# A change to a kernel

A Trainium2 kernel in Tile for eight cores. Each change is traced through the code before it is run; then its result is given, and at the end why.

## The inputs

From the reference program:

~~~python
kernel_name = 'mk_adaln_d1_jaxref_r8_272dc4'
~~~

The reference program's inputs, by name, type and shape, before any split over the cores:

~~~text
L0_attn_x: bfloat16 [8, 256, 256]
L0_attn_rms1_w: bfloat16 [256]
L0_attn_rms2_w: bfloat16 [256]
L0_attn_Wq: bfloat16 [256, 1536]
L0_attn_Wk: bfloat16 [256, 1536]
L0_attn_Wv: bfloat16 [256, 3072]
L0_attn_Wa: bfloat16 [256, 32]
L0_attn_Wb: bfloat16 [256, 32]
L0_attn_Wg: bfloat16 [256, 3072]
L0_attn_dt_bias: bfloat16 [32]
L0_attn_A_log: bfloat16 [32]
L0_attn_conv_q_w: bfloat16 [1536, 4]
L0_attn_conv_k_w: bfloat16 [1536, 4]
L0_attn_conv_v_w: bfloat16 [3072, 4]
L0_attn_gnorm_w: bfloat16 [96]
L0_attn_Wo: bfloat16 [3072, 256]
L0_attn_W1: bfloat16 [256, 704]
L0_attn_W3: bfloat16 [256, 704]
L0_attn_W2: bfloat16 [704, 256]
L0_ffn_gate_w: bfloat16 [256, 8]
L0_ffn_w1: bfloat16 [8, 256, 128]
L0_ffn_b1: bfloat16 [8, 128]
L0_ffn_w2: bfloat16 [8, 128, 256]
L0_ffn_b2: bfloat16 [8, 256]
L0_ffn_shared_w1: bfloat16 [256, 256]
L0_ffn_shared_b1: bfloat16 [256]
L0_ffn_shared_w2: bfloat16 [256, 256]
L0_ffn_shared_b2: bfloat16 [256]
L0_c: bfloat16 [8, 256]
L0_wmod: bfloat16 [256, 1536]
~~~

## The kernel

This version passes the check below. Parts that the changes do not touch are left out, as marked.

~~~python
from contextlib import ExitStack
from concourse import bass, mybir
F32 = mybir.dt.float32
BF = mybir.dt.bfloat16
I32 = mybir.dt.int32
AF = mybir.ActivationFunctionType
ALU = mybir.AluOpType
AX = mybir.AxisListType
CORES = ("core_a", "core_b", "hbm")
T, D = 256, 256
H, DK, DV = 32, 48, 96
NG, GH = 8, 4
INTER = 704
RMS_EPS = 1e-5
L2_EPS = 1e-6
LN_EPS = 1e-5
# ... lines 17 to 21 left out
def kernel(tc, ins, outs):
    nc = tc.nc
    out = outs[0][:, :, :]
    ins = {k: v[tuple(slice(None) for _ in v.shape)] for k, v in ins.items()}
    es = ExitStack()
    with es:
        const = es.enter_context(tc.tile_pool(name="const", bufs=1))
        work = es.enter_context(tc.tile_pool(name="work", bufs=2))
        grp = es.enter_context(tc.tile_pool(name="grp", bufs=1))
# ... lines 31 to 33 left out
def _body(tc, nc, ins, out, const, work, grp, rot, psum):
    NOSYNC = mybir.DependencyInfo(mybir.DependencyClass.NoSync, mybir.DependencyReason.DATA)
    V, S, G, PE = nc.vector, nc.scalar, nc.gpsimd, nc.tensor
    class Bank:
        def __init__(self, shape, dtype=F32, tag="d", bufs=4):
            self.t = psum.tile(shape, dtype, name="ps_" + tag, tag=tag, bufs=bufs)
            self.last = None
        def mm(self, o, lhsT, rhs, start=True, stop=True):
            i = PE.matmul(o, lhsT=lhsT, rhs=rhs, start=start, stop=stop, skip_group_check=True)
            self._chain(i)
        def tr(self, o, in_, ident):
            self._chain(PE.transpose(o, in_, ident))
        def _chain(self, i):
            if self.last is not None:
                tc.add_manual_dep(i.ins, self.last, NOSYNC, reason="bank order")
            self.last = i.ins.name
    def rsqrt(x, n, tag, e=None):
        e = e or V
        y = work.tile([128, n], F32, name=tag + "y", tag=f"rsy{n}{tag}")
        t = work.tile([128, n], F32, name=tag + "t", tag=f"rst{n}{tag}")
        e.tensor_scalar(y[:].bitcast(I32), x.bitcast(I32), -0.5, 1597463007.0, ALU.mult, ALU.add)
        for it in range(2):
            if e is V:
                e.tensor_tensor(t[:], x, y[:], ALU.mult)
                e.scalar_tensor_tensor(t[:], t[:], -0.5, y[:], ALU.mult, ALU.mult)
                e.scalar_tensor_tensor(x if it == 1 else y[:], t[:], 1.5, y[:], ALU.add, ALU.mult)
            else:
                e.tensor_tensor(t[:], x, y[:], ALU.mult)
                e.tensor_tensor(t[:], t[:], y[:], ALU.mult)
                e.tensor_scalar(t[:], t[:], -0.5, 1.5, ALU.mult, ALU.add)
                e.tensor_tensor(x if it == 1 else y[:], t[:], y[:], ALU.mult)
    def bc(ap, shape):
        return ap.to_broadcast(shape)
    xt = const.tile([128, 2, 256], BF, name="xt")
    xt_d = ins["L0_attn_x"][0].rearrange("(a p) d -> p a d", p=128)
    wmod = grp.tile([128, 2, 1536], BF, name="wmod", tag="wmod", bufs=1)
    wmod_d = ins["L0_wmod"].rearrange("(k p) n -> p k n", p=128)
    ct = const.tile([128, 2], BF, name="ct")
# ... lines 72 to 91 stand in the diff
    wg_d = ins["L0_attn_Wg"].rearrange("(k p) n -> p k n", p=128)
    def group_weights(g):
        wqk = grp.tile([128, 2, 2, 2, 2, 64], BF, name="wqk", bufs=3)
        wv = grp.tile([128, 2, 384], BF, name="wv", bufs=3)
        wg = grp.tile([128, 2, 384], BF, name="wg", bufs=3)
        V.memset(wqk[:, :, :, :, :, 48:64], 0.0)
        for w, src in enumerate((wk_d, wq_d)):
            for k in range(2):
                nc.sync.dma_start(out=wqk[:, k, w, :, :, 0:48], in_=src[:, k, g * 192:(g + 1) * 192].rearrange("p (h r c) -> p h r c", r=2, c=DK))
        nc.sync.dma_start(out=wv[:], in_=wv_d[:, :, g * 384:(g + 1) * 384])
        nc.sync.dma_start(out=wg[:], in_=wg_d[:, :, g * 384:(g + 1) * 384])
        return wqk, wv, wg
    ones = const.tile([128, 128], BF, name="ones")
    V.memset(ones[:], 1.0)
    ident = const.tile([128, 128], BF, name="ident")
    G.affine_select(out=ident[:], in_=ones[:], pattern=[[1, 128]], compare_op=ALU.is_equal, fill=0.0, base=0, channel_multiplier=-1)
    dsel = const.tile([96, 32], BF, name="dsel")
# ... lines 109 to 115 stand in the diff
    cs = work.tile([128, 2], F32, name="cs")
    V.tensor_tensor(cs[:], cth[:], ct[:], ALU.mult)
    csb = const.tile([128, 2, 128], BF, name="csb")
    V.tensor_copy(out=csb[:], in_=bc(cs[:].unsqueeze(2), [128, 2, 128]))
    mod = const.tile([128, 6, 256], F32, name="mod")
    ea = work.tile([128, 32], F32, name="ea")
    S.activation(ea[:], alog[:], AF.Exp)
    def mod_part(i):
        b = Bank([128, 512])
        for k in range(2):
            b.mm(b.t[:], csb[:, k], wmod[:, k, i * 512:(i + 1) * 512], start=k == 0, stop=k == 1)
        V.tensor_copy(out=mod[:, 2 * i:2 * i + 2], in_=b.t[:].rearrange("p (a d) -> p a d", a=2))
    def one_plus(i):
        V.tensor_scalar(mod[:, i], mod[:, i], 1.0, None, ALU.add)
    def clamp(i):
        both = work.tile([128, 2, 256], F32, name="clamp", tag="h2", bufs=1)
        a, s = both[:, 0], both[:, 1]
        V.scalar_tensor_tensor(a, mod[:, i], -1.0, mod[:, i], ALU.mult, ALU.max)
        V.tensor_scalar(a, a, 0.25, None, ALU.max)
        V.tensor_scalar(s, mod[:, i], 0.0, 2.0, ALU.is_ge, ALU.mult)
        V.tensor_scalar(s, s, -1.0, None, ALU.add)
# ... lines 137 to 180 stand in the diff
    V.tensor_copy(out=rms1f[:], in_=rms1[:])
    transposed(hT, hr, rms1f)
    triu = const.tile([128, 128], BF, name="triu")
    G.affine_select(out=triu[:], in_=ones[:], pattern=[[1, 128]], compare_op=ALU.is_ge, fill=0.0, base=0, channel_multiplier=-1)
    sfx = const.tile([128, 128], BF, name="sfx")
    G.affine_select(out=sfx[:], in_=ones[:], pattern=[[-1, 128]], compare_op=ALU.is_ge, fill=0.0, base=-1, channel_multiplier=1)
    blk1 = const.tile([128, 2], BF, name="blk1")
# ... lines 188 to 196 stand in the diff
    cps = Bank([128, 2, 4, 16], BF)
    cwqk = const.tile([128, 16, 2, 4], BF, name="cwqk")
    V.memset(cwqk[:], 0.0)
    for w in range(2):
        for r in range(2):
            v = cwqk_in[:, w, r].rearrange("h (c k) -> h c k", k=4)
            for k in range(4):
                cps.tr(cps.t[r * 64:r * 64 + 48, w, k], v[:, :, k], ident[0:16, 0:16])
    for r in range(2):
        V.tensor_copy(out=cwqk[r * 64:r * 64 + 48], in_=cps.t[r * 64:r * 64 + 48].rearrange("p w k h -> p h w k"))
    cps = Bank([128, 4, 24], BF)
    cwv = const.tile([128, 24, 4], BF, name="cwv")
    v = cwv_in[:].rearrange("i (c k) -> i c k", k=4)
    for k in range(4):
        cps.tr(cps.t[:, k], v[:, :, k], ident[0:24, 0:24])
    V.tensor_copy(out=cwv[:], in_=cps.t[:].rearrange("p k i -> p i k"))
    hsel = const.tile([4, 2, 128], BF, name="hsel")
    V.memset(hsel[:], 1.0)
    G.affine_select(out=hsel[:].rearrange("p a (r c) -> p (a r) c", r=2), in_=hsel[:].rearrange("p a (r c) -> p (a r) c", r=2),
                    pattern=[[1, 4], [0, 64]], compare_op=ALU.is_equal, fill=0.0, base=0, channel_multiplier=-1)
    wmask = const.tile([128, 5, 64], BF, name="wmask")
    V.memset(wmask[:], -1.0)
    for n in range(5):
# ... lines 220 to 230 stand in the diff
        V.memset(p[:, :, 0:3], 0.0)
    bab = Bank([128, 2, 64])
    for c in range(2):
        for k in range(2):
            bab.mm(bab.t[:, c], hT[:, k, c * 128:(c + 1) * 128], wab[:, k], start=k == 0, stop=k == 1)
    sp = work.tile([128, 2, 32], F32, name="sp")
    V.tensor_tensor(sp[:], bab.t[:, :, 0:32], bc(dtb[:].unsqueeze(1), [128, 2, 32]), ALU.add)
    S.activation(sp[:], sp[:], AF.Softplus)
    beta = const.tile([128, 2, 32], F32, name="beta")
    S.activation(beta[:], bab.t[:, :, 32:64], AF.Tanh, scale=0.5)
    V.tensor_scalar(beta[:], beta[:], 0.5, 0.5, ALU.mult, ALU.add)
    gg = work.tile([128, 2, 32], F32, name="gg")
    V.tensor_tensor(gg[:], sp[:], bc(ea[:].unsqueeze(1), [128, 2, 32]), ALU.mult)
    V.tensor_scalar(gg[:], gg[:], -1.0, -88.0, ALU.mult, ALU.max)
    gp = const.tile([128, 2, 3, 32], BF, name="gp")
    gres = work.tile([128, 2, 32], F32, name="gres")
    V.tensor_copy(out=gp[:, :, 0], in_=gg[:])
    V.tensor_tensor(gres[:], gg[:], gp[:, :, 0], ALU.subtract)
    V.tensor_copy(out=gp[:, :, 1], in_=gres[:])
    V.tensor_tensor(gres[:], gres[:], gp[:, :, 1], ALU.subtract)
    V.tensor_copy(out=gp[:, :, 2], in_=gres[:])
    E = const.tile([128, 32, 2, 128], BF, name="E", tag="E")
    bcum = Bank([128, 2, 32])
    for i in range(3):
        bcum.mm(bcum.t[:, 0], sfx[:], gp[:, 0, i], start=i == 0, stop=i == 2)
# ... lines 256 to 287 stand in the diff
    wo = const.tile([128, 24, 256], BF, name="wo")
    wo_d = ins["L0_attn_Wo"].rearrange("(i p) n -> p i n", p=128)
    for i in range(2):
        nc.sync.dma_start(out=wo[:, i * 12:(i + 1) * 12], in_=wo_d[:, i * 12:(i + 1) * 12])
    gnw = const.tile([128, 3], BF, name="gnw")
    gn_d = ins["L0_attn_gnorm_w"].unsqueeze(1)
    for i, p0, p1, c0 in ((0, 0, 96, 0), (0, 96, 128, 0), (1, 0, 64, 32), (1, 64, 128, 0), (2, 0, 32, 64), (2, 32, 128, 0)):
        nc.sync.dma_start(out=gnw[p0:p1, i:i + 1], in_=gn_d[c0:c0 + p1 - p0])
    rms2 = const.tile([128, 2], BF, name="rms2")
# ... lines 297 to 322 stand in the diff
    for i in range(3):
        V.tensor_scalar(wov[:, :, i], wov[:, :, i], gnf[:, i:i + 1], None, ALU.mult)
    pcnt = [0]
    def next_p():
        pcnt[0] += 1
# ... lines 328 to 336 stand in the diff
        kq = me["kq"] = grp.tile([128, 2, 8, 128], BF, name="kq", tag="kq", bufs=4)
        bss = Bank([128, 2, 4, 2], tag="s", bufs=1)
        for hl in range(2):
            hp = g * 2 + hl
            dg = rot.tile([128, 8, 128], BF, name="dgqk", tag="dgqk", bufs=2)
            G.affine_select(out=dg[:], in_=bc(cwqk[:, hp].rearrange("p w k -> p (w k)").unsqueeze(2), [128, 8, 128]),
                            pattern=[[0, 8], [1, 128]], compare_op=ALU.is_equal, fill=0.0, base=0, channel_multiplier=-1)
            b = Bank([128, 2, 256], tag="pc", bufs=3)
            for w in range(2):
                for k in range(2):
                    b.mm(b.t[:, w], wqk[:, k, w, hl].rearrange("p r c -> p (r c)"), hT[:, k], start=k == 0, stop=k == 1)
            p = next_p()
            S.copy(out=p[:, :, 3:259], in_=b.t[:])
            cb = Bank([128, 2, 256], tag="pc", bufs=3)
            for w in range(2):
                for k in range(4):
                    cb.mm(cb.t[:, w], dg[:, w * 4 + k], p[:, w, k:k + 256], start=k == 0, stop=k == 3)
            silu(kq[:, hl, 0:4].rearrange("p s t -> p (s t)"), cb.t[:].rearrange("p w t -> p (w t)"))
            sq = rot.tile([128, 4, 128], BF, name="sq", bufs=1)
            V.tensor_tensor(sq[:], kq[:, hl, 0:4], kq[:, hl, 0:4], ALU.mult)
            for s in range(4):
                bss.mm(bss.t[:, hl, s], sq[:, s], blk1[:])
            yield
        hs = slice(g * GH, (g + 1) * GH)
        rk = grp.tile([128, 2, 2, 2], F32, name="rk", bufs=2)
        V.tensor_scalar(rk[:], bss.t[:, :, 0:2].rearrange("p h c r -> p c h r"), L2_EPS, None, ALU.add)
# ... lines 363 to 369 stand in the diff
        st2 = grp.tile([128, 4, 4], BF, name="st2", bufs=2)
        G.tensor_tensor(st2[:, 0:2], brk[:], rkf, ALU.mult)
        G.tensor_tensor(st2[:, 2], st2[:, 1], ecum[:, 1, hs], ALU.mult)
        G.tensor_copy(out=st2[:, 3], in_=ecum[:, 1, hs])
        vt = me["vt"] = grp.tile([128, 2, 384], BF, name="vt", bufs=3)
        gt = me["gt"] = grp.tile([128, 2, 384], BF, name="gt", bufs=3)
        ps, dvs = [], []
        for j in range(3):
            dv = rot.tile([128, 4, 128], BF, name="dgv", tag="dgv", bufs=4)
            G.affine_select(out=dv[:], in_=bc(cwv[:, g * 3 + j].unsqueeze(2), [128, 4, 128]),
                            pattern=[[0, 4], [1, 128]], compare_op=ALU.is_equal, fill=0.0, base=0, channel_multiplier=-1)
            dvs.append(dv)
        for js in ((0, 1), (2,)):
            b = Bank([128, 2, 256], tag="pc", bufs=3)
            for w, j in enumerate(js):
                for k in range(2):
                    b.mm(b.t[:, w], wv[:, k, j * 128:(j + 1) * 128], hT[:, k], start=k == 0, stop=k == 1)
# ... lines 387 to 409 left out
        V.tensor_copy(out=st2T[:], in_=bst.t[:])
# ... lines 411 to 414 left out
        for hl in range(2):
# ... lines 416 to 419 left out
            yield
    def delta(g):
        me = st[g]
        kq, vt, gt, epsq = me["kq"], me["vt"], me["gt"], me["epsq"]
        hs = slice(g * GH, (g + 1) * GH)
        X = grp.tile([128, 8, 128], BF, name="X", bufs=2)
        Y = grp.tile([128, 8, 128], BF, name="Y", bufs=3)
        idv = ident[:].rearrange("p (a w) -> p a w", w=2)
        id0, id1 = (bc(idv[:, :, w].unsqueeze(1), [128, 8, 64]) for w in range(2))
        G.tensor_copy(out=X[:, :, 1::2], in_=id1)
        G.tensor_copy(out=Y[:, :, 0::2], in_=id0)
        BP = grp.tile([128, GH, 2, 2, 128], BF, name="BP", tag="BP", bufs=3)
        for hl in range(2):
            for r in range(2):
                b = Bank([128, 2, 2, 128])
                for c in range(2):
# ... lines 436 to 442 stand in the diff
            Wn = Wbuf[g % 2][n]
            def half(t, which, q=slice(None)):
                return t.rearrange("p q (a w b) -> p q a w b", w=2, b=bsz)[:, q, :, which]
# ... lines 446 to 490 stand in the diff
        for q in range(4):
            b.mm(b.t[:, q], Y[:, q * 2], vt[:, 0, q * DV:(q + 1) * DV])
        S.copy(out=dl[:, 0], in_=b.t[:])
        bk = Bank([128, 2, 128], BF)
        for hl in range(2):
            bk.tr(bk.t[:, hl], kq[:, hl, 0], ident[:])
        kt = grp.tile([128, 4, 64], BF, name="kt", bufs=2)
        V.tensor_tensor(kt[:], bk.t[:].rearrange("p h (r c) -> p (h r) c", c=64), bc(ecum[:, 0, hs].unsqueeze(2), [128, 4, 64]), ALU.mult)
        S1 = grp.tile([128, 2, 2, DV], BF, name="S1", bufs=2)
        G.memset(S1[:].bitcast(F32), 0.0)
        yield
        b = Bank([128, 2, 2 * DV])
        for hl in range(2):
            b.mm(b.t[:, hl], kt[:, 2 * hl:2 * hl + 2].rearrange("p r c -> p (r c)"), dl[:, 0, 2 * hl:2 * hl + 2].rearrange("p r v -> p (r v)"))
        V.tensor_copy(out=S1[0:64, :, 0], in_=b.t[0:64, :, 0:DV])
        S.copy(out=S1[64:128, :, 1], in_=b.t[64:128, :, DV:2 * DV])
# ... lines 507 to 509 left out
        for hl in range(2):
# ... lines 511 to 513 left out
        b = Bank([128, 4, DV])
        for q in range(4):
            b.mm(b.t[:, q], Y[:, q * 2 + 1], rhs1[:, q * DV:(q + 1) * DV])
        S.copy(out=dl[:, 1], in_=b.t[:])
        yield
        og = grp.tile([128, 2, 384], BF, name="og", bufs=2)
        oss = work.tile([128, 2, 4], F32, name="oss")
        for c in range(2):
            b = Bank([128, 4, DV])
            for q in range(4):
                if c == 1 and q % 2 == 0:
                    b.mm(b.t[:, q:q + 2], kq[:, q // 2, 7], S1[:, q // 2], start=True, stop=False)
                b.mm(b.t[:, q], BP[:, q, c, 0], dl[:, c, q], start=c == 0, stop=True)
            osq = work.tile([128, 4, DV], BF, name="osq")
            S.activation(osq[:], b.t[:], AF.Square)
            V.tensor_reduce(oss[:, c], osq[:], AX.X, ALU.add)
# ... lines 530 to 540 stand in the diff
                b.tr(b.t[:, i, c], og[:, c, i * 128:(i + 1) * 128], ident[:])
# ... lines 542 to 581 stand in the diff
    transposed(ffT, ff, rms2f)
    tail = const.tile([128, 8192], BF, name="tail", tag="E")
    hid = tail[:, 6656:8192].rearrange("p (i t) -> p i t", i=6)
    he = tail[:, 4096:6656].rearrange("p (e t) -> p e t", e=10)
    every = tail[:, 0:4096].rearrange("p (r f) -> p r f", r=8)
    for i in range(6):
        n = 128 if i < 5 else 64
        b = Bank([128, 2, 256], tag="pc", bufs=3)
        for w in range(2):
            for k in range(2):
                b.mm(b.t[0:n, w], w13[:, w, k, i * 128:i * 128 + n], ffT[:, k], start=k == 0, stop=k == 1)
# ... lines 593 to 613 stand in the diff
            bl.mm(bl.t[:, c], h2T[:, k, c * 128:(c + 1) * 128], gwt[:, k], start=k == 0, stop=k == 1)
    lg = work.tile([128, 2, 8], F32, name="lg")
    V.tensor_copy(out=lg[:], in_=bl.t[:])
    gates = work.tile([128, 2, 8], BF, name="gates")
    for c in range(2):
        top = work.tile([128, 8], F32, name="top")
        V.max(out=top[:], in_=lg[:, c])
        th = work.tile([128, 1], F32, name="th")
        V.tensor_tensor(th[:], top[:, 0:1], top[:, 1:2], ALU.subtract)
        S.activation(th[:], th[:], AF.Tanh, scale=0.5)
        p2 = work.tile([128, 1], F32, name="p2")
        V.tensor_scalar(p2[:], th[:], -0.5, 0.5, ALU.mult, ALU.add)
        ga = work.tile([128, 8], F32, name="ga")
        V.tensor_scalar(ga[:], lg[:, c], top[:, 0:1], th[:], ALU.is_ge, ALU.mult)
        V.tensor_scalar(ga[:], ga[:], p2[:], None, ALU.add)
        V.scalar_tensor_tensor(gates[:, c], lg[:, c], top[:, 1:2], ga[:], ALU.is_ge, ALU.mult)
    bt = Bank([8, 2, 128], BF)
    for c in range(2):
# ... lines 632 to 641 stand in the diff
            for k in range(2):
                b.mm(b.t[:, j], we1[:, k, e2 * 2 + j], h2T[:, k], start=k == 0, stop=k == 1)
        for j in range(2):
            S.activation(he[:, e2 * 2 + j], b.t[:, j], AF.Gelu, bias=b1t[:, e2 * 2 + j:e2 * 2 + j + 1])
        if e2 < 4:
            bg = Bank([128, 2, 2, 128])
            for j in range(2):
                for c in range(2):
                    bg.mm(bg.t[:, j, c], bc(gates[:, c, e2 * 2 + j:e2 * 2 + j + 1], [128, 128]), ident[:])
            V.tensor_tensor(he[:, e2 * 2:e2 * 2 + 2], he[:, e2 * 2:e2 * 2 + 2], bg.t[:].rearrange("p j c t -> p j (c t)"), ALU.mult)
    b = Bank([128, 2, 256])
    for c in range(2):
        b.mm(b.t[:, c], gT[:, c], b2[:], start=True, stop=False)
# ... lines 655 to 664 stand in the diff
        cc.wait_inc(recv, 16, acquire=[every])
    nc.sync.dma_start(out=out.rearrange("r (c p) d -> p r c d", p=128), in_=every.rearrange("p r (c d) -> p r c d", c=2))
~~~

## The check

Each version is built for the chip and then run in the instruction-level simulator with its race detector on. The run must end, and the outputs must be finite and agree with the reference within bounds. A version can fail by a data race, a semaphore race, a deadlock, NaN or inf, wrong values, a read of memory that it has not written, or a refusal by the build. The simulator fills memory that was never written with NaN and refuses most reads of bytes that still belong to an earlier tile. Tile gives a tile its slot at its first write; tiles of one tag take their slots in the order in which the code first writes them, while other ready work may be reordered; a deadlock over slots is found when the kernel is built.

## Change 1, to the kernel above

~~~diff
--- before.py
+++ after.py
@@ -72,20 +72,20 @@
     nc.scalar.dma_start(out=ct[:], in_=ins["L0_c"][0].rearrange("(k p) -> p k", p=128))
     nc.sync.dma_start(out=xt[:], in_=xt_d)
     nc.sync.dma_start(out=wmod[:, :, 0:512], in_=wmod_d[:, :, 0:512])
-    cwqk_in = const.tile([16, 2, 2, 192], BF, name="cwqk_in")
-    nc.scalar.dma_start(out=cwqk_in[:, 0], in_=ins["L0_attn_conv_k_w"].rearrange("(h r c) k -> h r (c k)", r=2, c=DK))
-    nc.scalar.dma_start(out=cwqk_in[:, 1], in_=ins["L0_attn_conv_q_w"].rearrange("(h r c) k -> h r (c k)", r=2, c=DK))
-    cwv_in = const.tile([24, 512], BF, name="cwv_in")
-    nc.scalar.dma_start(out=cwv_in[:], in_=ins["L0_attn_conv_v_w"].rearrange("(i p) k -> i (p k)", p=128))
-    wab = const.tile([128, 2, 64], BF, name="wab")
-    nc.scalar.dma_start(out=wab[:, :, 0:32], in_=ins["L0_attn_Wa"].rearrange("(k p) n -> p k n", p=128))
-    nc.scalar.dma_start(out=wab[:, :, 32:64], in_=ins["L0_attn_Wb"].rearrange("(k p) n -> p k n", p=128))
     rms1 = const.tile([128, 2], BF, name="rms1")
     nc.sync.dma_start(out=rms1[:], in_=ins["L0_attn_rms1_w"].rearrange("(k p) -> p k", p=128))
+    wab = const.tile([128, 2, 64], BF, name="wab")
+    nc.sync.dma_start(out=wab[:, :, 0:32], in_=ins["L0_attn_Wa"].rearrange("(k p) n -> p k n", p=128))
+    nc.sync.dma_start(out=wab[:, :, 32:64], in_=ins["L0_attn_Wb"].rearrange("(k p) n -> p k n", p=128))
+    cwqk_in = const.tile([16, 2, 2, 192], BF, name="cwqk_in")
+    nc.sync.dma_start(out=cwqk_in[:, 0], in_=ins["L0_attn_conv_k_w"].rearrange("(h r c) k -> h r (c k)", r=2, c=DK))
+    nc.sync.dma_start(out=cwqk_in[:, 1], in_=ins["L0_attn_conv_q_w"].rearrange("(h r c) k -> h r (c k)", r=2, c=DK))
     alog = const.tile([128, 32], BF, name="alog")
     nc.sync.dma_start(out=alog[:], in_=bc(ins["L0_attn_A_log"].unsqueeze(0), [128, 32]))
     dtb = const.tile([128, 32], BF, name="dtb")
     nc.sync.dma_start(out=dtb[:], in_=bc(ins["L0_attn_dt_bias"].unsqueeze(0), [128, 32]))
+    cwv_in = const.tile([24, 512], BF, name="cwv_in")
+    nc.sync.dma_start(out=cwv_in[:], in_=ins["L0_attn_conv_v_w"].rearrange("(i p) k -> i (p k)", p=128))
     wk_d = ins["L0_attn_Wk"].rearrange("(k p) n -> p k n", p=128)
     wq_d = ins["L0_attn_Wq"].rearrange("(k p) n -> p k n", p=128)
     wv_d = ins["L0_attn_Wv"].rearrange("(k p) n -> p k n", p=128)
@@ -109,7 +109,38 @@
     for i in range(3):
         G.affine_select(out=dsel[32 * i:32 * i + 32], in_=ones[32 * i:32 * i + 32, 0:32], pattern=[[1, 32]], compare_op=ALU.is_equal, fill=0.0, base=0, channel_multiplier=-1)
     dL = [const.tile([128, 128], BF, name=f"dL{c}") for c in range(2)]
-    dR = [const.tile([128, 32, 128], BF, name=f"dR{c}", tag=f"dR{c}") for c in range(2)]
+    dR = const.tile([128, 32, 2, 128], BF, name="dR", tag="dR")
+    def stats2(src, tagp):
+        st = work.tile([128, 2, 6], F32, name=tagp + "st", tag="lnst")
+        mv = work.tile([128, 2, 2], F32, name=tagp + "mv", tag="lnmv")
+        for c in range(2):
+            V.bn_stats(out=st[:, c], in_=src[:, c])
+            V.bn_aggr(out=mv[:, c], in_=st[:, c])
+        return mv
+    def ln_scale(src, tagp):
+        mv = stats2(src, tagp)
+        rs = work.tile([128, 2], F32, name=tagp + "rs", tag="lnrs")
+        V.tensor_scalar(rs[:], mv[:, :, 1], LN_EPS, None, ALU.add)
+        rsqrt(rs[:], 2, "")
+        return mv, rs
+    def rms_scaled(dst, src, tagp):
+        mv = stats2(src, tagp)
+        ms = work.tile([128, 2], F32, name=tagp + "ms", tag="lnrs")
+        V.tensor_tensor(ms[:], mv[:, :, 0], mv[:, :, 0], ALU.mult)
+        V.scalar_tensor_tensor(ms[:], ms[:], RMS_EPS, mv[:, :, 1], ALU.add, ALU.add)
+        rsqrt(ms[:], 2, "")
+        for c in range(2):
+            V.tensor_scalar(dst[:, c], src[:, c], ms[:, c:c + 1], None, ALU.mult)
+    def transposed(dst, src, wcol, bcol=None):
+        for k in range(2):
+            b = Bank([128, 256], BF)
+            for c in range(2):
+                b.tr(b.t[:, c * 128:(c + 1) * 128], src[:, c, k * 128:(k + 1) * 128], ident[:])
+            if bcol is None:
+                V.tensor_scalar(dst[:, k], b.t[:], wcol[:, k:k + 1], None, ALU.mult)
+            else:
+                V.tensor_scalar(dst[:, k], b.t[:], wcol[:, k:k + 1], bcol[:, k:k + 1], ALU.mult, ALU.add)
+    ln_mv, ln_rs = ln_scale(xt, "ln1")
     cth = work.tile([128, 2], F32, name="cth")
     S.activation(cth[:], ct[:], AF.Tanh, scale=0.5)
     V.tensor_scalar(cth[:], cth[:], 0.5, 0.5, ALU.mult, ALU.add)
@@ -137,44 +168,14 @@
         V.tensor_tensor(mod[:, i], a, s, ALU.mult)
     mod_part(0)
     one_plus(1)
-    for c in range(2):
-        S.copy(out=dR[c][0:96], in_=bc(dsel[:].unsqueeze(2), [96, 32, 128]))
-    def transposed(dst, src, wcol):
-        for k in range(2):
-            b = Bank([128, 256], BF)
-            for c in range(2):
-                b.tr(b.t[:, c * 128:(c + 1) * 128], src[:, c, k * 128:(k + 1) * 128], ident[:])
-            if wcol is None:
-                V.tensor_copy(out=dst[:, k], in_=b.t[:])
-            else:
-                V.tensor_scalar(dst[:, k], b.t[:], wcol[:, k:k + 1], None, ALU.mult)
+    for i in range(2):
+        S.copy(out=dR[0:96, i * 16:(i + 1) * 16].rearrange("p h c t -> p h (c t)"), in_=bc(dsel[:, i * 16:(i + 1) * 16].unsqueeze(2), [96, 16, 256]))
     h = const.tile([128, 2, 256], F32, name="h", tag="h")
     hr = work.tile([128, 2, 256], BF, name="hr", tag="ff", bufs=1)
-    def stats2(src, tagp):
-        st = work.tile([128, 2, 6], F32, name=tagp + "st", tag="lnst")
-        mv = work.tile([128, 2, 2], F32, name=tagp + "mv", tag="lnmv")
-        for c in range(2):
-            V.bn_stats(out=st[:, c], in_=src[:, c])
-            V.bn_aggr(out=mv[:, c], in_=st[:, c])
-        return mv
-    def layernorm_mod(dst, src, scale_i, shift_i, tagp):
-        mv = stats2(src, tagp)
-        rs = work.tile([128, 2], F32, name=tagp + "rs", tag="lnrs")
-        V.tensor_scalar(rs[:], mv[:, :, 1], LN_EPS, None, ALU.add)
-        rsqrt(rs[:], 2, "")
-        for c in range(2):
-            V.tensor_scalar(dst[:, c], src[:, c], mv[:, c, 0:1], rs[:, c:c + 1], ALU.subtract, ALU.mult)
-            V.tensor_tensor(dst[:, c], dst[:, c], mod[:, scale_i], ALU.mult)
-            V.tensor_tensor(dst[:, c], dst[:, c], mod[:, shift_i], ALU.add)
-    def rms_scaled(dst, src, tagp):
-        mv = stats2(src, tagp)
-        ms = work.tile([128, 2], F32, name=tagp + "ms", tag="lnrs")
-        V.tensor_tensor(ms[:], mv[:, :, 0], mv[:, :, 0], ALU.mult)
-        V.scalar_tensor_tensor(ms[:], ms[:], RMS_EPS, mv[:, :, 1], ALU.add, ALU.add)
-        rsqrt(ms[:], 2, "")
-        for c in range(2):
-            V.tensor_scalar(dst[:, c], src[:, c], ms[:, c:c + 1], None, ALU.mult)
-    layernorm_mod(h, xt, 1, 0, "ln1")
+    for c in range(2):
+        V.tensor_scalar(h[:, c], xt[:, c], ln_mv[:, c, 0:1], ln_rs[:, c:c + 1], ALU.subtract, ALU.mult)
+        V.tensor_tensor(h[:, c], h[:, c], mod[:, 1], ALU.mult)
+        V.tensor_tensor(h[:, c], h[:, c], mod[:, 0], ALU.add)
     rms_scaled(hr, h, "r1")
     hT = const.tile([128, 2, 256], BF, name="hT")
     rms1f = const.tile([128, 2], F32, name="rms1f")
@@ -188,9 +189,6 @@
     V.memset(blk1[:], 0.0)
     V.memset(blk1[0:64, 0:1], 1.0)
     V.memset(blk1[64:128, 1:2], 1.0)
-    neg = const.tile([128, 4, 128], BF, name="neg")
-    V.memset(neg[:], 0.0)
-    G.affine_select(out=neg[:], in_=neg[:], pattern=[[0, 4], [1, 128]], compare_op=ALU.is_ge, fill=-30000.0, base=0, channel_multiplier=-1)
     for c in range(2):
         V.memset(dL[c][96:128], 1.0)
     gw = {0: group_weights(0)}
@@ -220,11 +218,11 @@
         wm = wmask[:, n].rearrange("p (a b) -> p a b", b=1 << n)
         G.affine_select(out=wm, in_=wm, pattern=[[-(2 << n), 64 >> n], [0, 1 << n]], compare_op=ALU.is_ge, fill=0.0, base=-(1 << n), channel_multiplier=1)
         G.affine_select(out=wm, in_=wm, pattern=[[2 << n, 64 >> n], [0, 1 << n]], compare_op=ALU.is_ge, fill=0.0, base=(2 << n) - 1, channel_multiplier=-1)
+        G.affine_select(out=wm, in_=wm, pattern=[[-(2 << n), 64 >> n], [-1, 1 << n]], compare_op=ALU.not_equal, fill=1.0, base=0, channel_multiplier=1)
     Wbuf = [[const.tile([128, 8, 128], BF, name=f"Wn{i}_{n}") for n in range(7)] for i in range(2)]
-    for n in range(7):
-        (G if n % 2 else V).memset(Wbuf[0][n][:].bitcast(F32), 0.0)
-    for n in range(7):
-        G.memset(Wbuf[1][n][:].bitcast(F32), 0.0)
+    for i in range(2):
+        for n in range(7):
+            V.tensor_copy(out=Wbuf[i][n][:], in_=bc(ident[:].unsqueeze(1), [128, 8, 128]))
     NPB = 4
     pbuf = [const.tile([128, 2, 259], BF, name=f"pbuf{i}") for i in range(NPB)]
     for p in pbuf:
@@ -256,32 +254,47 @@
     for i in range(3):
         bcum.mm(bcum.t[:, 1], triu[:], gp[:, 1, i], start=i == 0, stop=i == 2)
     ecum = const.tile([128, 2, 32], F32, name="ecum")
-    S.activation(ecum[:], bcum.t[:], AF.Exp)
-    for c in range(2):
-        bG = Bank([96, 128])
+    cume = work.tile([128, 2, 32], F32, name="cume", bufs=1)
+    V.tensor_copy(out=cume[:], in_=bcum.t[:])
+    bG = Bank([96, 2, 128])
+    for c in range(2):
         g3 = work.tile([128, 3, 3, 32], BF, name="g3")
         V.tensor_copy(out=g3[:], in_=bc(gp[:, c].unsqueeze(2), [128, 3, 3, 32]))
         for i in range(3):
-            bG.mm(bG.t[:], g3[:, i].rearrange("p a h -> p (a h)"), triu[:], start=i == 0, stop=i == 2)
-        par = work.tile([96, 128], BF, name="gpart", bufs=1)
-        r1 = work.tile([96, 128], F32, name="gr1", bufs=1)
-        V.tensor_copy(out=par[:], in_=bG.t[:])
-        V.tensor_tensor(r1[:], bG.t[:], par[:], ALU.subtract)
-        mid = work.tile([96, 128], BF, name="gmid", bufs=1)
-        V.tensor_copy(out=mid[:], in_=r1[:])
-        V.tensor_copy(out=par[32:64], in_=mid[32:64])
-        V.tensor_tensor(r1[64:96], r1[64:96], mid[64:96], ALU.subtract)
-        V.tensor_copy(out=par[64:96], in_=r1[64:96])
-        V.tensor_scalar(dL[c][0:96], par[:], -1.0, None, ALU.mult)
-        for i in range(3):
-            nc.scalar.dma_start(out=dR[c][96 + i:97 + i], in_=par[32 * i:32 * i + 32, :])
-    for g in range(NG):
-        for c in range(2):
-            for h0 in (g * GH,):
+            bG.mm(bG.t[:, c], g3[:, i].rearrange("p a h -> p (a h)"), triu[:], start=i == 0, stop=i == 2)
+    par = work.tile([96, 2, 128], BF, name="gpart", bufs=1)
+    r1 = work.tile([96, 2, 128], F32, name="gr1", bufs=1)
+    mid = work.tile([96, 2, 128], BF, name="gmid", bufs=1)
+    V.tensor_copy(out=par[:], in_=bG.t[:])
+    V.tensor_tensor(r1[:], bG.t[:], par[:], ALU.subtract)
+    V.tensor_copy(out=mid[:], in_=r1[:])
+    V.tensor_tensor(r1[64:96], r1[64:96], mid[64:96], ALU.subtract)
+    V.tensor_copy(out=par[32:64], in_=mid[32:64])
+    V.tensor_copy(out=par[64:96], in_=r1[64:96])
+    for i in range(3):
+        (nc.sync if i == 1 else nc.scalar).dma_start(out=dR[96 + i:97 + i], in_=par[32 * i:32 * i + 32])
+    for c in range(2):
+        V.tensor_scalar(dL[c][0:96], par[:, c], -1.0, None, ALU.mult)
+    last_exp = None
+    def decay_matrices():
+        nonlocal last_exp
+        for g in range(NG):
+            dd = grp.tile([128, 2, 4, 128], F32, name="dd", tag="BP", bufs=3)
+            for c in range(2):
+                h0 = g * GH
+                if g == 0 and c == 0:
+                    ei = S.activation(ecum[:], cume[:], AF.Exp)
+                    for x in early_silu:
+                        tc.add_manual_dep(ei.ins, x, NOSYNC, reason="one table switch")
                 b = Bank([128, 4, 128])
-                b.mm(b.t[:], dL[c][0:99], dR[c][0:99, h0:h0 + 4], start=True, stop=False)
-                b.mm(b.t[:], ident[:], neg[:], start=False, stop=True)
-                last_exp = S.activation(E[:, h0:h0 + 4, c], b.t[:], AF.Exp)
+                b.mm(b.t[:], dL[c][0:99], dR[0:99, h0:h0 + 4, c])
+                V.tensor_scalar(dd[:, c], b.t[:], 0.0, None, ALU.min)
+                last_exp = S.activation(E[:, h0:h0 + 4, c], dd[:, c], AF.Exp)
+                if g == 0 and c == 0:
+                    for x in early_silu:
+                        tc.add_manual_dep(last_exp.ins, x, NOSYNC, reason="one table switch")
+                G.affine_select(out=E[:, h0:h0 + 4, c], in_=E[:, h0:h0 + 4, c], pattern=[[0, 4], [1, 128]],
+                                compare_op=ALU.is_ge, fill=0.0, base=0, channel_multiplier=-1)
     gw[1] = group_weights(1)
     gw[2] = group_weights(2)
     nc.sync.dma_start(out=wmod[:, :, 512:1536], in_=wmod_d[:, :, 512:1536])
@@ -297,26 +310,6 @@
     nc.sync.dma_start(out=rms2[:], in_=ins["L0_attn_rms2_w"].rearrange("(k p) -> p k", p=128))
     rms2f = const.tile([128, 2], F32, name="rms2f")
     V.tensor_copy(out=rms2f[:], in_=rms2[:])
-    w13 = const.tile([128, 2, 2, INTER], BF, name="w13", tag="dR0")
-    nc.sync.dma_start(out=w13[:, 0], in_=ins["L0_attn_W1"].rearrange("(k p) n -> p k n", p=128))
-    nc.sync.dma_start(out=w13[:, 1], in_=ins["L0_attn_W3"].rearrange("(k p) n -> p k n", p=128))
-    gwt = const.tile([128, 2, 8], BF, name="gwt")
-    nc.sync.dma_start(out=gwt[:], in_=ins["L0_ffn_gate_w"].rearrange("(k p) n -> p k n", p=128))
-    late1 = const.tile([128, 4096], BF, name="late1", tag="dR1")
-    we1 = late1[:, 0:2560].rearrange("p (k e n) -> p k e n", k=2, e=10)
-    w2 = late1[:, 2560:4096].rearrange("p (i n) -> p i n", i=6)
-    for k in range(2):
-        nc.sync.dma_start(out=we1[:, k, 0:8], in_=ins["L0_ffn_w1"].rearrange("e (k p) n -> k p e n", p=128)[k])
-        nc.sync.dma_start(out=we1[:, k, 8:10], in_=ins["L0_ffn_shared_w1"].rearrange("(k p) (e n) -> k p e n", p=128, n=128)[k])
-    nc.sync.dma_start(out=w2[:, 0:5], in_=ins["L0_attn_W2"][0:640].rearrange("(i p) n -> p i n", p=128))
-    nc.sync.dma_start(out=w2[0:64, 5], in_=ins["L0_attn_W2"][640:704])
-    b1in = const.tile([10, 128], BF, name="b1in")
-    nc.sync.dma_start(out=b1in[0:8], in_=ins["L0_ffn_b1"][:, :])
-    nc.sync.dma_start(out=b1in[8:10], in_=ins["L0_ffn_shared_b1"].rearrange("(e n) -> e n", n=128))
-    b2 = const.tile([8, 256], BF, name="b2")
-    nc.sync.dma_start(out=b2[:], in_=ins["L0_ffn_b2"][:, :])
-    sb2 = const.tile([1, 256], BF, name="sb2")
-    nc.sync.dma_start(out=sb2[:], in_=ins["L0_ffn_shared_b2"].unsqueeze(0))
     gnf = const.tile([128, 3], F32, name="gnf")
     V.tensor_copy(out=gnf[:], in_=gnw[:])
     wov = wo[:].rearrange("p (a i) n -> p a i n", i=3)
@@ -328,9 +321,13 @@
         return pbuf[pcnt[0] % NPB]
     oacc = const.tile([128, 2, 256], F32, name="oacc")
     st = [dict() for _ in range(NG)]
+    early_silu = []
     def silu(out, in_):
         i = S.activation(out, in_, AF.Silu)
-        tc.add_manual_dep(i.ins, last_exp.ins.name, NOSYNC, reason="one table switch")
+        if last_exp is None:
+            early_silu.append(i.ins.name)
+        else:
+            tc.add_manual_dep(i.ins, last_exp.ins.name, NOSYNC, reason="one table switch")
     def conv(g):
         me = st[g]
         wqk, wv, wg = gw.pop(g)
@@ -363,7 +360,7 @@
         epsq = me["epsq"] = grp.tile([128, 2, 4], F32, name="epsq", bufs=4)
         V.tensor_scalar(epsq[:].rearrange("p c (h r) -> p c h r", r=2), bss.t[:, :, 2:4].rearrange("p h c r -> p c h r"),
                         L2_EPS, float(DK) * RMS_EPS, ALU.add, ALU.mult)
-        rsqrt(rk[:].rearrange("p c h r -> p (c h r)"), 8, "rk", G)
+        rsqrt(rk[:].rearrange("p c h r -> p (c h r)"), 8, "rk", G if g else V)
         rkf = rk[:].rearrange("p c h r -> p c (h r)")
         brk = grp.tile([128, 2, 4], F32, name="brk", bufs=2)
         G.tensor_tensor(brk[:], beta[:, :, hs], rkf, ALU.mult)
@@ -436,7 +433,10 @@
                     b.mm(b.t[:, c], kq[r * 64:(r + 1) * 64, hl, c], kq[r * 64:(r + 1) * 64, hl, 2 + c:6:2])
                 hh = 2 * hl + r
                 V.tensor_tensor(BP[:, hh], b.t[:], bc(E[:, g * GH + hh].unsqueeze(2), [128, 2, 2, 128]), ALU.mult)
-            yield
+            bd = BP[:, 2 * hl:2 * hl + 2].rearrange("p h c w t -> p (h c) w t")[:, :, 1]
+            G.affine_select(out=bd, in_=bd, pattern=[[0, 4], [1, 128]], compare_op=ALU.not_equal, fill=1.0, base=0, channel_multiplier=-1)
+            yield
+        parts = [slice(0, 4), slice(4, 8)] if g == NG - 1 else [slice(0, 8)]
         for n in range(7):
             bsz = 1 << n
             nb = 64 // bsz
@@ -446,45 +446,45 @@
             def flat(t, q=slice(None)):
                 return t[:, q].rearrange("p q (a b) -> p q a b", b=bsz)
             b = Bank([128, 8, 64])
-            for q in range(8):
-                rhs = idv[:, :, 0].unsqueeze(2) if n == 0 else half(X[:], 0, q)
-                b.mm(b.t[:, q].rearrange("p (a b) -> p a b", b=bsz), BP[:, q // 2, q % 2, 1], rhs)
-            if n < 5:
-                V.tensor_tensor(half(Wn[:], 0), flat(b.t[:]), bc(wmask[:, n].rearrange("p (a b) -> p a b", b=bsz).unsqueeze(1), [128, 8, nb, bsz]), ALU.mult)
-            else:
-                for a in range(nb):
-                    rows = slice((2 * a + 1) * bsz, (2 * a + 2) * bsz)
-                    S.activation(half(Wn[:], 0)[rows, :, a], flat(b.t[:])[rows, :, a], AF.Copy, scale=-1.0)
-            bx = None
+            for qs in parts:
+                nq = qs.stop - qs.start
+                for q in range(qs.start, qs.stop):
+                    rhs = idv[:, :, 0].unsqueeze(2) if n == 0 else half(X[:], 0, q)
+                    b.mm(b.t[:, q].rearrange("p (a b) -> p a b", b=bsz), BP[:, q // 2, q % 2, 1], rhs)
+                if n < 5:
+                    V.tensor_tensor(half(Wn[:], 0, qs), flat(b.t[:], qs), bc(wmask[:, n].rearrange("p (a b) -> p a b", b=bsz).unsqueeze(1), [128, nq, nb, bsz]), ALU.mult)
+                else:
+                    for a in range(nb):
+                        rows = slice((2 * a + 1) * bsz, (2 * a + 2) * bsz)
+                        S.activation(half(Wn[:], 0, qs)[rows, :, a], flat(b.t[:], qs)[rows, :, a], AF.Copy, scale=-1.0)
             if n == 0:
-                V.tensor_tensor(X[:, :, 0::2], Wn[:, :, 0::2], id0, ALU.add)
+                for qs in parts:
+                    S.copy(out=X[:, qs, 0::2], in_=Wn[:, qs, 0::2])
             elif n < 6:
                 bx = Bank([128, 8, 64])
+                for qs in parts:
+                    for q in range(qs.start, qs.stop):
+                        bx.mm(bx.t[:, q].rearrange("p (a b) -> p a b", b=bsz), Y[:, q], half(Wn[:], 0, q))
+                    if n < 5:
+                        S.copy(out=half(X[:], 0, qs), in_=flat(bx.t[:], qs))
+                    else:
+                        for a in range(nb):
+                            r2 = slice((2 * a + 1) * bsz, (2 * a + 2) * bsz)
+                            S.copy(out=half(X[:], 0, qs)[r2, :, a], in_=flat(bx.t[:], qs)[r2, :, a])
+            by = Bank([128, 8, 64])
+            for qs in parts:
+                for q in range(qs.start, qs.stop):
+                    rhs = idv[:, :, 1].unsqueeze(2) if n == 0 else half(Y[:], 1, q)
+                    by.mm(by.t[:, q].rearrange("p (a b) -> p a b", b=bsz), Wn[:, q], rhs)
                 if n < 5:
-                    bx.mm(flat(bx.t[:]), ident[:], half(X[:], 0), start=True, stop=False)
-                for q in range(8):
-                    bx.mm(bx.t[:, q].rearrange("p (a b) -> p a b", b=bsz), Y[:, q], half(Wn[:], 0, q), start=n == 5, stop=True)
-            by = Bank([128, 8, 64])
-            if n in (1, 3):
-                by.mm(flat(by.t[:]), ident[:], half(Y[:], 1), start=True, stop=False)
-            for q in range(8):
-                rhs = idv[:, :, 1].unsqueeze(2) if n == 0 else half(Y[:], 1, q)
-                by.mm(by.t[:, q].rearrange("p (a b) -> p a b", b=bsz), Wn[:, q], rhs, start=n not in (1, 3), stop=True)
-            if n < 5:
-                if bx is not None:
-                    S.copy(out=half(X[:], 0), in_=flat(bx.t[:]))
-                if n == 0:
-                    V.tensor_tensor(Y[:, :, 1::2], by.t[:], id1, ALU.add)
-                elif n % 2 == 0:
-                    V.tensor_tensor(half(Y[:], 1), flat(by.t[:]), half(Y[:], 1), ALU.add)
+                    if n % 2 == 0:
+                        V.tensor_copy(out=half(Y[:], 1, qs), in_=flat(by.t[:], qs))
+                    else:
+                        S.copy(out=half(Y[:], 1, qs), in_=flat(by.t[:], qs))
                 else:
-                    S.copy(out=half(Y[:], 1), in_=flat(by.t[:]))
-            else:
-                for a in range(nb):
-                    r1, r2 = slice(2 * a * bsz, (2 * a + 1) * bsz), slice((2 * a + 1) * bsz, (2 * a + 2) * bsz)
-                    if bx is not None:
-                        S.copy(out=half(X[:], 0)[r2, :, a], in_=flat(bx.t[:])[r2, :, a])
-                    V.tensor_copy(out=half(Y[:], 1)[r1, :, a], in_=flat(by.t[:])[r1, :, a])
+                    for a in range(nb):
+                        r1 = slice(2 * a * bsz, (2 * a + 1) * bsz)
+                        V.tensor_copy(out=half(Y[:], 1, qs)[r1, :, a], in_=flat(by.t[:], qs)[r1, :, a])
             yield
         dl = grp.tile([128, 2, 4, DV], BF, name="dl", bufs=2)
         b = Bank([128, 4, DV])
@@ -530,11 +530,13 @@
             V.tensor_tensor(og[:, c], b.t[:].rearrange("p q v -> p (q v)"), gt[:, c], ALU.mult)
         yield
         V.scalar_tensor_tensor(oss[:], oss[:], 1.0 / DV, epsq[:], ALU.mult, ALU.add)
-        rsqrt(oss[:].rearrange("p c h -> p (c h)"), 8, "o", G)
+        rsqrt(oss[:].rearrange("p c h -> p (c h)"), 8, "o", G if g < NG - 2 else V)
         for c in range(2):
             ogv = og[:, c].rearrange("p (h v) -> p h v", v=DV)
-            G.tensor_tensor(ogv, ogv, bc(oss[:, c].unsqueeze(2), [128, 4, DV]), ALU.mult)
-        yield
+            (G if g < NG - 1 else V).tensor_tensor(ogv, ogv, bc(oss[:, c].unsqueeze(2), [128, 4, DV]), ALU.mult)
+        yield
+        if g < NG - 2:
+            yield
         b = Bank([128, 3, 2, 128], BF)
         for i in range(3):
             for c in range(2):
@@ -542,40 +544,94 @@
         ogT = me["ogT"] = grp.tile([128, 3, 2, 128], BF, name="ogT", bufs=2)
         S.copy(out=ogT[:], in_=b.t[:])
         yield
-        if g % 2 == 1:
+        gs = (g,) if g >= NG - 2 else (g - 1, g) if g % 2 == 1 else ()
+        if gs:
             b = Bank([128, 2, 256])
+            n = 3 * len(gs)
             for c in range(2):
-                for i in range(6):
-                    b.mm(b.t[:, c], st[g - 1 + i // 3]["ogT"][:, i % 3, c], wo[:, (g - 1) * 3 + i], start=i == 0, stop=i == 5)
-            V.tensor_tensor(oacc[:], (h if g == 1 else oacc)[:], b.t[:], ALU.add)
-        yield
+                for i in range(n):
+                    b.mm(b.t[:, c], st[gs[i // 3]]["ogT"][:, i % 3, c], wo[:, gs[0] * 3 + i], start=i == 0, stop=i == n - 1)
+                V.tensor_tensor(oacc[:, c], (h if g == 1 else oacc)[:, c], b.t[:, c], ALU.add)
+        yield
+    modT = const.tile([128, 2, 2], F32, name="modT")
     def late_mod():
-        mod_part(1)
-        yield
-        mod_part(2)
-        yield
-        one_plus(4)
+        for i in (2, 5):
+            b = Bank([128, 256])
+            for k in range(2):
+                b.mm(b.t[:], csb[:, k], wmod[:, k, i * 256:(i + 1) * 256], start=k == 0, stop=k == 1)
+            V.tensor_copy(out=mod[:, i], in_=b.t[:])
+            yield
+        b = Bank([128, 2, 2])
+        for i in range(2):
+            for d in range(2):
+                for k in range(2):
+                    c0 = (3 + i) * 256 + d * 128
+                    b.mm(b.t[:, i, d:d + 1], wmod[:, k, c0:c0 + 128], csb[:, k, 0:1], start=k == 0, stop=k == 1)
+        V.tensor_copy(out=modT[:], in_=b.t[:])
+        V.tensor_scalar(modT[:, 1], modT[:, 1], 1.0, None, ALU.add)
         clamp(2)
         clamp(5)
         yield
+        V.tensor_tensor(w2[:, 0:5], w2[:, 0:5], bc(mod[:, 2].unsqueeze(1), [128, 5, 256]), ALU.mult)
+        V.tensor_tensor(w2[0:64, 5], w2[0:64, 5], mod[0:64, 2], ALU.mult)
+        yield
+        nc.sync.dma_start(out=we2[:, 0:8], in_=ins["L0_ffn_w2"].rearrange("e p n -> p e n"))
+        nc.sync.dma_start(out=we2[:, 8:10], in_=ins["L0_ffn_shared_w2"].rearrange("(e p) n -> p e n", p=128))
+        yield
+        for _ in range(6):
+            yield
+        for e in range(0, 10, 5):
+            V.tensor_tensor(we2[:, e:e + 5], we2[:, e:e + 5], bc(mod[:, 5].unsqueeze(1), [128, 5, 256]), ALU.mult)
+            yield
+        V.tensor_tensor(b2[:], b2[:], mod[0:8, 5], ALU.mult)
+        V.tensor_tensor(sb2[:], sb2[:], mod[0:1, 5], ALU.mult)
+        bb1 = Bank([128, 10], BF)
+        bb1.tr(bb1.t[:], b1in[:], ident[0:10, 0:10])
+        V.tensor_copy(out=b1t[:], in_=bb1.t[:])
+        yield
     PERIOD, LEAD = 6, 8
+    first = conv(0)
+    next(first)
+    next(first)
+    decay_matrices()
+    late = const.tile([128, 8192], BF, name="late", tag="dR")
+    w13 = late[:, 0:4 * INTER].rearrange("p (w k n) -> p w k n", w=2, k=2)
+    nc.sync.dma_start(out=w13[:, 0], in_=ins["L0_attn_W1"].rearrange("(k p) n -> p k n", p=128))
+    nc.sync.dma_start(out=w13[:, 1], in_=ins["L0_attn_W3"].rearrange("(k p) n -> p k n", p=128))
+    gwt = const.tile([128, 2, 8], BF, name="gwt")
+    nc.sync.dma_start(out=gwt[:], in_=ins["L0_ffn_gate_w"].rearrange("(k p) n -> p k n", p=128))
+    late1 = late[:, 4096:8192]
+    we1 = late1[:, 0:2560].rearrange("p (k e n) -> p k e n", k=2, e=10)
+    w2 = late1[:, 2560:4096].rearrange("p (i n) -> p i n", i=6)
+    for k in range(2):
+        nc.sync.dma_start(out=we1[:, k, 0:8], in_=ins["L0_ffn_w1"].rearrange("e (k p) n -> k p e n", p=128)[k])
+        nc.sync.dma_start(out=we1[:, k, 8:10], in_=ins["L0_ffn_shared_w1"].rearrange("(k p) (e n) -> k p e n", p=128, n=128)[k])
+    nc.sync.dma_start(out=w2[:, 0:5], in_=ins["L0_attn_W2"][0:640].rearrange("(i p) n -> p i n", p=128))
+    nc.sync.dma_start(out=w2[0:64, 5], in_=ins["L0_attn_W2"][640:704])
+    b1in = const.tile([10, 128], BF, name="b1in")
+    nc.sync.dma_start(out=b1in[0:8], in_=ins["L0_ffn_b1"][:, :])
+    nc.sync.dma_start(out=b1in[8:10], in_=ins["L0_ffn_shared_b1"].rearrange("(e n) -> e n", n=128))
+    b2 = const.tile([8, 256], BF, name="b2")
+    nc.sync.dma_start(out=b2[:], in_=ins["L0_ffn_b2"][:, :])
+    sb2 = const.tile([1, 256], BF, name="sb2")
+    nc.sync.dma_start(out=sb2[:], in_=ins["L0_ffn_shared_b2"].unsqueeze(0))
     live = []
     slot = 0
     extra = late_mod()
     while True:
         if slot % PERIOD == 0 and slot // PERIOD < NG:
-            live.append(conv(slot // PERIOD))
+            live.append(conv(slot // PERIOD) if slot else first)
         if slot >= LEAD and (slot - LEAD) % PERIOD == 0 and (slot - LEAD) // PERIOD < NG:
             live.append(delta((slot - LEAD) // PERIOD))
         if slot == 4 * PERIOD:
+            b1t = const.tile([128, 10], F32, name="b1t")
             live.append(extra)
+        if slot == 4 * PERIOD + 4:
+            we2 = grp.tile([128, 10, 256], BF, name="we2", tag="wmod", bufs=1)
         if not live:
             break
         live = [x for x in live if next(x, live) is not live]
         slot += 1
-    we2 = grp.tile([128, 10, 256], BF, name="we2", tag="wmod", bufs=1)
-    nc.sync.dma_start(out=we2[:, 0:8], in_=ins["L0_ffn_w2"].rearrange("e p n -> p e n"))
-    nc.sync.dma_start(out=we2[:, 8:10], in_=ins["L0_ffn_shared_w2"].rearrange("(e p) n -> p e n", p=128))
     ff = work.tile([128, 2, 256], BF, name="ff", tag="ff", bufs=1)
     rms_scaled(ff, oacc, "r2")
     ffT = const.tile([128, 2, 256], BF, name="ffT")
@@ -593,21 +649,22 @@
         sl = work.tile([128, 256], BF, name="sl")
         S.activation(sl[0:n], b.t[0:n, 0], AF.Silu)
         V.tensor_tensor(hid[0:n, i], sl[0:n], b.t[0:n, 1], ALU.mult)
+    x1 = const.tile([128, 2, 256], F32, name="x1", tag="h")
+    V.tensor_tensor(x1[:], oacc[:], bc(mod[:, 2].unsqueeze(1), [128, 2, 256]), ALU.mult)
+    V.tensor_tensor(x1[:], x1[:], xt[:], ALU.add)
     b = Bank([128, 2, 256])
     for c in range(2):
         for i in range(6):
             n = 128 if i < 5 else 64
             b.mm(b.t[:, c], hid[0:n, i, c * 128:(c + 1) * 128], w2[0:n, i], start=i == 0, stop=i == 5)
-    x1 = const.tile([128, 2, 256], F32, name="x1", tag="h")
-    V.tensor_tensor(x1[:], oacc[:], b.t[:], ALU.add)
-    V.tensor_tensor(x1[:], x1[:], bc(mod[:, 2].unsqueeze(1), [128, 2, 256]), ALU.mult)
-    V.tensor_tensor(x1[:], x1[:], xt[:], ALU.add)
-    h2 = work.tile([128, 2, 256], F32, name="h2", tag="h2", bufs=1)
+    for c in range(2):
+        V.tensor_tensor(x1[:, c], x1[:, c], b.t[:, c], ALU.add)
     h2b = work.tile([128, 2, 256], BF, name="h2b", bufs=1)
-    layernorm_mod(h2, x1, 4, 3, "ln2")
-    V.tensor_copy(out=h2b[:], in_=h2[:])
+    mv, rs = ln_scale(x1, "ln2")
+    for c in range(2):
+        V.tensor_scalar(h2b[:, c], x1[:, c], mv[:, c, 0:1], rs[:, c:c + 1], ALU.subtract, ALU.mult)
     h2T = const.tile([128, 2, 256], BF, name="h2T")
-    transposed(h2T, h2b, None)
+    transposed(h2T, h2b, modT[:, 1], modT[:, 0])
     bl = Bank([128, 2, 8])
     for c in range(2):
         for k in range(2):
@@ -632,10 +689,6 @@
         bt.tr(bt.t[:, c], gates[:, c], ident[:])
     gT = work.tile([8, 2, 128], BF, name="gT")
     V.tensor_copy(out=gT[:], in_=bt.t[:])
-    bb1 = Bank([128, 10], BF)
-    bb1.tr(bb1.t[:], b1in[:], ident[0:10, 0:10])
-    b1t = const.tile([128, 10], F32, name="b1t")
-    V.tensor_copy(out=b1t[:], in_=bb1.t[:])
     for e2 in range(5):
         b = Bank([128, 2, 256], tag="pc", bufs=3)
         for j in range(2):
@@ -655,10 +708,9 @@
         b.mm(b.t[:, c], ones[0:1, :], sb2[:], start=False, stop=False)
         for e in range(10):
             b.mm(b.t[:, c], he[:, e, c * 128:(c + 1) * 128], we2[:, e], start=False, stop=e == 9)
-    res = work.tile([128, 2, 256], F32, name="res", tag="h2", bufs=1)
-    V.tensor_tensor(res[:], b.t[:], bc(mod[:, 5].unsqueeze(1), [128, 2, 256]), ALU.mult)
     mine = const.tile([128, 512], BF, name="mine")
-    V.tensor_tensor(mine[:].rearrange("p (c d) -> p c d", c=2), res[:], x1[:], ALU.add)
+    for c in range(2):
+        V.tensor_tensor(mine[:, c * 256:(c + 1) * 256], b.t[:, c], x1[:, c], ALU.add)
     with tc.collective(replica_groups=[list(range(8))], shared_outs=[every], sems=1) as cc:
         (recv,) = cc.sems
         cc.remote_dma_broadcast_einops(every, mine[:], remote_sem=recv, repeat="R p f -> S p R f")
~~~

### Trace

1. The hunks, in order.
- Loads: cwqk_in, wab and cwv_in move from the scalar queue to sync; shapes unchanged.
- Two `dR` tiles become `dR[128,32,2,128]`. The helpers move up, and `transposed` gains `bcol`. LN statistics of `xt` are taken early.
- `dR` rows 0:96 are filled by two copies; `h` is computed inline.
- `neg` is removed. `wmask` gets a third select; `Wbuf` starts as identity.
- Decay: `cume`, a joint `bG`, and `decay_matrices` with `dd` in tag "BP".
- Late weights move into `late`, tag "dR". `silu` keeps `early_silu`. Some rsqrt calls go to V.
- Delta: unit diagonal in BP, `parts`, new X/Y updates, output projection per group for the last two groups.
- `late_mod`, `modT`, weights scaled by `mod`, `we2` at slot 28, and a changed FFN tail.

2. Early LN. `ln_mv, ln_rs = ln_scale(xt, "ln1")` takes one lnmv and one lnrs buffer. `rms_scaled(hr, h, "r1")` takes the second of each, bufs=2. The three operations on `h` read `ln_mv`/`ln_rs` before r1 and use mod[1] and mod[0], both written by `mod_part(0)`, with `one_plus(1)` done. Closed.

3. Does `dR` hold the same matrix? `dR[0:96, i*16:...]` merges (c t) to 256, source `[96,16,256]`; i=0,1 cover heads 0 to 31. Rows 96 to 98 come from `par[32*i:32*i+32]`, [32,2,128] into [1,32,2,128], 8192 elements each side in order h,c,t. The passing form also had an extra leading 1. `dL[c][96:128]` is 1.0 and `dL[c][0:96]` is -par[:, c]. The matmul reads only rows 0:99, all written. The product is G[t]-G[s] per head, as before.

4. Three-part split. par=bf(G), r1=G-par, mid=bf(r1), r1[64:96] minus mid, par[32:64]=mid, par[64:96]=r1. Block 1 holds the second part and block 2 the third. `bG` is [96,2,128] fp32, 1 KiB in one bank. The c=0 group ends before c=1's start; by the Trainium skill on PSUM, that start clears bits and not data. Closed.

5. Masking. Without `neg`, can the unmasked exponent overflow? `V.tensor_scalar(dd[:, c], b.t[:], 0.0, None, ALU.min)` caps it at 0, so exp is at most 1. The select keeps t-p>=0 and writes 0 elsewhere. GpSimd touches only SBUF E here. `dd` is 2·4·128·4 = 4096 bytes; BP is 4·2·2·128·2 = 4096, so the tag does not grow. The four dd tiles use three slots; the fourth waits for dd(0)'s two exps, already issued.

6. Can the order edges make a cycle? `first` runs two segments, hl=0 and 1, with `last_exp` None, so two silus go in `early_silu`. The ecum exp and the first decay exp go after them. Those silus read hT, wqk, dg and pbuf, none made by decay. Later silus depend on the final exp. No edge points back. `ecum` is next read in conv(0) after its second yield, after `decay_matrices()` wrote it. `early_silu` is bound before that call, and `nonlocal last_exp` has its binding. Banks are d 4 + pc 3 + s 1 = 8; the open `bss` uses s while decay uses d.

7. `late` is 8192·2 = 16384 bytes, the size of dR (32·2·128·2). Its first DMA follows every dR matmul in code. w13 takes columns 0:2816, and we1/w2 take 4096:8192 with no overlap. The sync DMAs feeding conv(0) come earlier, so the slot wait closes no loop.

8. Triangular solve. BP[:,:,c,1] gets diagonal 1 through `bd`, a [128,4,128] view; (h c) merges because the strides are 512 and 256. The third wmask select is zero where p = (2<<n)a + b, the diagonal of the half-0 columns, and puts 1 there.
- n=0: b.t[i,a] = BP[2a,i]. Masked, the even Wn columns are 1 at row 2a and -L at row 2a+1; the odd columns stay identity from Wbuf. X even is copied from Wn; X odd is id1. Y even is id0; Y odd is Wn^T's odd columns. Thus Y=X^T.
- n=2: is the diagonal of L·X exactly 1? L is lower with exact zeros above, from E's fill, and X is lower unit, so only k=p contributes, 1·1. Hence Wn=I-W and `bx`=X·Wn contains the old X without the removed identity matmul. `by`=Wn^T·Y likewise.
- n=5: only rows 32:64 and 96:128 of each half-0 column block are rewritten; the identity diagonal lies in the other rows and survives reuse by g+2. X rows r2 were zero there, so X·Wn equals X·W. n=6: rows 64:128, Y only.
Left-half Y columns need no change, since W has no left-half rows. Closed.

9. `parts`. For g=7, PE writes q 0:4 of a bank, V or S reads it, then PE writes q 4:8. Could that collide? The access is within one tile, and Tile serializes two engines on one bank. Each q is start/stop alone, so clearing bits harms nothing. Part two reads Y[:, 4:8], which part one did not write.

10. Projection with NG=8: g=1,3,5 take pairs, g=6 and 7 single. The wo indices are 0..5, 6..11, 12..17, 18..20, 21..23, each once. `h` seeds at g==1. ogT bufs=2 holds each even one until its pair is done; the extra yield delays g<6 by one slot against a period of six.

11. `late_mod` starts at slot 24: mod[2], mod[5] at 24 and 25, modT and clamps at 26, w2 at 27, we2 DMA at 28. `we2` and `b1t` are bound in the main loop before the generator step of their slot. wmod's last read is slot 26, before we2's first write in the shared slot (6144 bytes against 5120). Is the generator finished before use? It ends near slot 38; delta(7) begins at 50. The b2, sb2 and b1t changes are therefore complete before the FFN code.

12. modT. out[p] = sum over k of wmod[., k, (3+i)·256+d·128+p]·cs, so modT[:,0] is shift 3 and modT[:,1] scale 4, plus one. `transposed(h2T, h2b, modT[:, 1], modT[:, 0])` uses column k for features k·128+p: scale, then add. mod[3] and mod[4] are no longer written, and no printed line reads them.

13. Tail algebra. x1 = oacc·mod2 + xt + hid·(w2·mod2), equal to the old form. The final sum uses we2, b2 and sb2 scaled by mod5, plus x1. `x1` reuses "h", last read at delta(1). The scaled bf16 weights and h2b rounded before its scale add small rounding; a changed top-two choice is a remote risk.

14. Engines. The V route of `rsqrt` is the one used elsewhere. par, r1 and mid operands start in the same quadrant. No new GpSimd operand lies in PSUM. Net space is near zero: neg's 1 KiB goes, par, r1, mid and cume add about 1.25 KiB.

15. No fault found. The riskiest access is the unit-diagonal solve; `fill=1.0` in both the BP and wmask selects, with identity in `Wbuf`, closes it. A pass is expected, with rounding or an unseen line as the remainder.

Verdict before the run: it passes the check (chance of passing: 88 in 100).

### Result

The version passed the check.

## Why change 1 passed

A near version produced NaN or inf:

~~~text
concourse.bass_interp.WorkerFailure: Worker process crashed during simulation: 1 (exit code 1), 2 (exit code 1), 3 (exit code 1), 4 (exit code 1), 5 (exit code 1), 6 (exit code 1), 7 (exit code 1), 8 (exit code 1)
Worker 1 raised bass_rust.NonfiniteError: dt.float32@ps_d_477_set:[[512, 128], [1, 512]]_acted has 7837 nonfinite elements, 11.95831298828125%
(The other workers' errors are in this exception's `raised`, and on stderr.)
~~~

From that version to this one:

~~~diff
--- before.py
+++ after.py
@@ -280,4 +280,5 @@
         nonlocal last_exp
         for g in range(NG):
+            dd = grp.tile([128, 2, 4, 128], F32, name="dd", tag="BP", bufs=3)
             for c in range(2):
                 h0 = g * GH
@@ -288,5 +289,6 @@
                 b = Bank([128, 4, 128])
                 b.mm(b.t[:], dL[c][0:99], dR[0:99, h0:h0 + 4, c])
-                last_exp = S.activation(E[:, h0:h0 + 4, c], b.t[:], AF.Exp)
+                V.tensor_scalar(dd[:, c], b.t[:], 0.0, None, ALU.min)
+                last_exp = S.activation(E[:, h0:h0 + 4, c], dd[:, c], AF.Exp)
                 if g == 0 and c == 0:
                     for x in early_silu:
~~~

The change removes `neg`, the additive -30000 that used to push the anti-causal exponents far below zero before `AF.Exp`. After it, the matmul of `dL[c][0:99]` with `dR[0:99, h0:h0 + 4, c]` leaves G[t]-G[p] unmasked. G accumulates `gg`, which `ALU.mult, ALU.max` with -1.0 and -88.0 holds in a non-positive range, so for t<p the difference can be a large positive number.

The later `affine_select` writes 0.0 into those entries of E, but only after the exponential. `V.tensor_scalar(dd[:, c], b.t[:], 0.0, None, ALU.min)` caps the exponent at 0 first, so exp stays at most about 1. Wanted entries have t>=p and an exponent at or below 0 apart from rounding, so the cap leaves them essentially unchanged.

The near version lacks `dd` and the cap, and feeds `b.t[:]` straight to `AF.Exp`. Its message reports 7837 nonfinite elements in a [128, 512] view of a `ps_d` tile, 11.958 % of 65536. The name ends in `_acted` and the shape is that of `Bank([128, 4, 128])`, which this activation reads directly there. Only the lines of the cap differ, so the nonfinite values come from the uncapped exponential, and the run stopped although the select would later have zeroed them.

The rule comes from the message: a nonfinite result of an activation fails the run even where a later instruction overwrites it.

On a chip. No chip run of this version is shown, and a pass in the simulator leaves that open.

The trace in hindsight. Step 5 decided it: it asked whether the unmasked exponent overflows and closed it with the `ALU.min` line, which is exactly what the near version lacks.

Step 6 is false in "Those silus read hT, wqk, dg and pbuf, none made by decay": a silu there reads `cb.t`, a PSUM tile; hT, wqk, dg and p feed the matmuls before it. The conclusion stands.

Step 5 miscounts in "The four dd tiles use three slots": `for g in range(NG)` with NG = 8 makes eight `dd` tiles, and each from the fourth on waits for the exps of the one three before it. Those exps come earlier in the code, so its conclusion stands.

Step 8 drops a sign in "X·Wn equals X·W": with its own Wn=I-W and X zero in those rows, the product there is -X·W, which is what the code copies.

Recounted and holding: dd and BP 4096 bytes each, `late` and `dR` 16384, `we2` 5120 against 6144.

The run settles the doubts of steps 13 and 15 for this check's inputs. Step 11's yields and step 8's solve are consistent with the pass. Step 3's comparison with the passing code's two `dR` tiles rests on printed lines. The bank total of step 6 counts only the tags in printed lines, since the pool's own lines are left out.

To carry over. When an additive mask before an exponential is replaced by zeroing after it, check that something bounds the masked exponents first, since the simulator stops at the activation's nonfinite result.
